# A change to a kernel

A Trainium2 kernel in raw Bass. Each change is traced through the code before it is run; then its result is given, and at the end why.

## The inputs

From the reference program:

~~~python
kernel_name = 'mk_xattn_ffn_d2_seqx_r4_d2b562'
~~~

The reference program's inputs, by name, type and shape:

~~~text
x: float32 [16, 128, 256]
ctx_1024: float32 [16, 128, 256]
L0_xattn_Wq: float32 [256, 256]
L0_xattn_Wk: float32 [256, 256]
L0_xattn_Wv: float32 [256, 256]
L0_xattn_Wo: float32 [256, 256]
L0_ffn_ln1_g: float32 [256]
L0_ffn_ln1_b: float32 [256]
L0_ffn_w1: float32 [1024, 256]
L0_ffn_b1: float32 [1024]
L0_ffn_ln2_g: float32 [1024]
L0_ffn_ln2_b: float32 [1024]
L0_ffn_w2: float32 [256, 1024]
L0_ffn_b2: float32 [256]
L1_xattn_ifgate_w: float32 [16, 768]
L1_xattn_ifgate_b: float32 [16]
L1_xattn_outnorm_w: float32 [256]
L1_ffn_weight: float32 [256, 256]
L1_ffn_gate_w: float32 [8, 256]
L1_ffn_lora_U: float32 [8, 16, 256]
L1_ffn_lora_V: float32 [8, 256, 16]
~~~

## The kernel

This version passes the check below. Parts that the changes do not touch are left out, as marked.

~~~python
from contextlib import ExitStack
import concourse.bass as bass
from concourse import mybir
F32 = mybir.dt.float32
BF16 = mybir.dt.bfloat16
ALU = mybir.AluOpType
ACT = mybir.ActivationFunctionType
AX_X = mybir.AxisListType.X
NB, S, D = 16, 128, 256
KC = D // 128
H0, DH0 = 16, 16
H1, DH1 = 8, 32
F = 1024
FC = F // 128
E, R = 8, 16
ER = E * R
NM = D + ER + E
EPS = 1e-5
# ... lines 19 to 24 stand in the diff
SETS = 3
NG = NB // GP
SETS_STORED = [len(range(i, NG, SETS)) * STORED for i in range(SETS)]
class Turn:
    def __init__(self, b, slot, used):
        self.b, self.slot, self.used = b, slot, used
def peeled(t, n, unroll, stages):
    return [Turn(b, b % unroll, b // unroll) if 0 <= b < n else None for b in range(t, t - stages, -1)]
# ... lines 33 to 35 left out
def done(eng, sem, at, count, per=1, extra=0):
    if isinstance(at.b, int) and per * (at.b + count) + extra <= 0:
        return
    eng.wait_ge(sem, (at.b + count) * per + extra)
class Chain:
    def __init__(self, eng, sem, per):
        self.eng, self.sem, self.per = eng, sem, per
    def start(self, at):
        self.base, self.n = at.b * self.per, 0
    def mark(self, ins):
        self.n += 1
        ins.then_inc(self.sem, 1)
        return self.base + self.n
    def link(self, ins):
        self.eng.wait_ge(self.sem, self.mark(ins))
    def end(self):
        assert self.n == self.per, (self.n, self.per)
def build(nc, A):
    ctx = ExitStack()
    with ctx:
        def sb(name, shape, dt=F32):
            return ctx.enter_context(nc.sbuf_tensor(name, shape, dt))
        def sem(name):
            return ctx.enter_context(nc.semaphore(name))
        scr_q = nc.dram_tensor("scr_q", [NG, PARTS, GP, 128, KC * S], BF16, kind="Internal").ap()
        scr_k = nc.dram_tensor("scr_k", [NG, PARTS, GP, 128, KC * S], BF16, kind="Internal").ap()
        X = sb("X", [128, NB, D])
        CTXT = sb("CTXT", [128, KC, NB * S])
        QT = sb("QT", [128, KC, NB * S])
# ... lines 65 to 72 left out
        ln1g, ln1b, b2r, gain = [rows[:, i * D:(i + 1) * D] for i in range(4)]
        ln2g, ln2b, b1r = [rows[:, 4 * D + i * F:4 * D + (i + 1) * F] for i in range(3)]
        gbias = rows[:, 4 * D + 3 * F:]
        identf = sb("identf", [128, 128]); identb = sb("identb", [128, 128], BF16)
# ... lines 77 to 88 left out
        lnT = [sb(f"lnT{i}", [128, KC, GP * S]) for i in range(2)]
        qpart = [sb(f"qpart{i}", [128, PARTS, GP, KC * S], BF16) for i in range(SETS)]
        kpart = [sb(f"kpart{i}", [128, PARTS, GP, KC * S], BF16) for i in range(SETS)]
        rest = [sb(f"rest{i}", [128, KC * GP * S]) for i in range(2)]
        flatq = QT[:].rearrange("p c t -> p (c t)").bitcast(BF16).rearrange("p (n h t) -> p n h t", n=4, h=H0)
        qst = [sb(f"qst{i}", [128, H0, S], BF16)[:] for i in range(2)] + [flatq[:, i] for i in range(2)]
# ... lines 95 to 101 stand in the diff
        s_wqk = sem("qk_weights_loaded"); s_w = sem("other_weights_loaded")
        s_wvo = sem("vo_weights_loaded"); s_w12 = [sem(f"ffn_weights_loaded{i}") for i in range(2)]
        s_const = sem("constants_ready"); s_cc = sem("constants_chain")
        s_wq = sem("weight_means_chain"); s_tq = sem("ternary_chain"); s_sr = sem("rows_scaled"); s_rows = sem("first_rows_loaded"); s_rows2 = sem("other_rows_loaded")
# ... lines 106 to 108 left out
        p_st = sem("p_stats_chain"); p_ve = sem("p_variance_ready"); p_rs = sem("p_rstd_ready")
        p_ln = sem("p_ln_ready"); p_tr = sem("p_ln_transposed"); p_lnT = sem("p_lnT_ready")
        p_q = sem("p_q_projected"); p_k = sem("p_k_projected"); p_hi = sem("p_hi_ready")
        p_rest = sem("p_rest_ready"); p_mid = sem("p_mid_ready"); p_parts = sem("p_parts_ready"); p_low = sem("p_lo_k_ready")
# ... lines 113 to 118 stand in the diff
        a_y = sem("a_y_ready"); a_t2 = sem("a_y_transposed_back"); a_yT2 = sem("a_y_columns_ready")
        a_o = sem("a_out_projected"); a_x = sem("a_x_updated")
        ctxT_v = A["ctxT"].rearrange("(c p) t -> p c t", p=128)
# ... lines 122 to 125 left out
        gl = 2 * [qst[i].rearrange("p h t -> p (h t)").bitcast(F32) for i in range(2)]
        n2 = 2 * [kst[i].rearrange("p h t -> p (h t)").bitcast(F32) for i in range(2)]
        flat2 = w2f[:].rearrange("p c n -> p (c n)")
        u2 = flat2[:, 0:F]
        h2T = sb("h2T", [128, FC, S], BF16)
        junk = sb("junk", [128, 2])
        t1 = sb("t1", [128, D])
        homes = [buf[:].rearrange("p n j x -> p (n j x)").bitcast(F32) for buf in qpart[0:2] + kpart[0:2]]
        homes += [buf[:].rearrange("p j x -> p (j x)") for buf in lnb]
        u1 = [home[:, i * D:(i + 1) * D] for home in homes for i in range(home.shape[1] // D)]
        hT = sb("hT", [128, KC, S], BF16)
        sm1 = [sb(f"sm1_{i}", [128, 16]) for i in range(2)]
# ... lines 138 to 140 left out
        unit1 = sb("unit1", [128, NB]); least = sb("least", [128, 1])
        mv23 = [sb(f"mv23_{i}", [128, 2, 2]) for i in range(2)]
        nm23 = [sb(f"nm23_{i}", [128, 2]) for i in range(2)]; ve23 = [sb(f"ve23_{i}", [128, 2]) for i in range(2)]
# ... lines 144 to 150 stand in the diff
        b_c2 = sem("b_stats2_chain"); b_c4 = sem("b_stats3_chain"); b_mv = sem("b_ones_placed")
        b_ve = sem("b_variances_ready"); b_rs = sem("b_rstds_ready"); b_sh = sem("b_shifts_ready")
        b_n2 = sem("b_normed_ready"); b_g2 = sem("b_gained_ready"); b_h2 = sem("b_normed2_ready")
# ... lines 154 to 162 left out
        aT = sb("aT", [128, S]); MT = sb("MT", [128, S])
        resg = sb("resg", [128, S])
        part = sb("gpart", [128, PARTS, S], BF16)
        Atok = sb("Atok", [128, NB, H1]); MPARTS = sb("MPARTS", [128, 4, S], BF16)
# ... lines 167 to 188 left out
        nd = sb("nd", [128, D]); xT = sb("xT", [128, KC, S])
# ... lines 190 to 200 left out
        block = ctx.enter_context(nc.Block())
        @block.sync
        def _(sp):
            def load_group(g):
# ... lines 205 to 208 left out
                sp.dma_start(X[:, rows_g, :], x_v[:, rows_g, :]).then_inc(p_x[g % 4], 16)
                sp.dma_start(CTXT[:, :, cols_g], ctxT_v[:, :, cols_g]).then_inc(p_x[g % 4], 16)
            def load_weights(part):
                if part == 0:
                    sp.dma_start(rows[:, 0:4 * D], A["rows"][0:4 * D].partition_broadcast(128)).then_inc(s_rows, 16)
# ... lines 214 to 219 left out
                else:
# ... lines 221 to 223 left out
                    sp.dma_start(gcol[:], A["rows"][4 * D + 3 * F:].unsqueeze(1)).then_inc(s_w, 16)
            def store_parts(g):
                sp.wait_ge(p_low, g + 1)
                sp.wait_ge(p_parts, g + 1)
                for buf, scr in ((qpart, scr_q), (kpart, scr_k)):
                    sp.dma_start(scr[g].rearrange("n j p x -> p (n j) x"),
                                 buf[g % SETS][:].rearrange("p n j x -> p (n j) x")).then_inc(p_stored[g % SETS], 16)
            def load_stacks(at, part=slice(0, 6)):
                done(sp, a_s2, at, -3, 4)
                g = at.b // GP
                sp.wait_ge(p_stored[g % SETS], (g // SETS + 1) * STORED)
# ... lines 235 to 237 left out
                for dst, src in ((q[0:48], qd[:, 0:1].to_broadcast([DH0, 3, H0 * S])), (k[0:48], kd),
                                 (q[48:80], qd[:, 1:2].to_broadcast([DH0, 2, H0 * S])), (k[48:80], kd[:, 0:2]),
                                 (q[80:96], qd[:, 2]), (k[80:96], kd[:, 0]))[part]:
                    sp.dma_start(dst.rearrange("p h t -> p (h t)"), src).then_inc(a_ld[at.slot], 16)
# ... lines 242 to 245 left out
            for g in range(NG):
                if g + 4 < NG:
                    load_group(g + 4)
                if g == NG - 5:
                    sp.dma_start(wvo[:], chunks(A["wvo"])).then_inc(s_wvo, 16)
                store_parts(g)
                if NG - 5 <= g < NG - 1:
                    first = (g - NG + 5) // 2
                    load_stacks(Turn(first, first, 0), (slice(0, 2), slice(2, 6))[(g - NG + 5) % 2])
            for b in (2, 3):
                load_stacks(Turn(b, b, 0))
# ... lines 257 to 263 left out
            def load_c(at):
                done(sp, c_pv, at, -1)
                sp.dma_start(vx2[at.slot % 2][:, :, 0:DH1],
                             A["ctx"][at.b].rearrange("t (h e) -> t h e", h=H1)).then_inc(c_ld[at.slot % 2], 16)
            def store_out(at):
                sp.wait_ge(d_o, at.b + 1)
                sp.dma_start(A["out"][at.b], outb[at.slot % 2]).then_inc(d_st[at.slot % 2], 16)
# ... lines 271 to 278 left out
        @block.gpsimd
        def _(pool):
            n = [0]
            def step(ins):
                n[0] += 1
# ... lines 284 to 289 stand in the diff
                                  pattern=[[-1, 128]], channel_multiplier=1))
            gp.memset(junk[:, 0:2], 0.0).then_inc(s_const, 1)
            pool.wait_ge(s_const, 1)
            def turn_p(f, _ln, _b):
                if f:
# ... lines 295 to 300 stand in the diff
                step(gp.memset(vx[i][:, :, DH0:32], 0.0))
                step(gp.memset(vx[i][:, :, DH0:DH0 + 1], 1.0))
            step(gp.memset(onesf[:], 1.0))
            step(gp.tensor_copy(identb[:], identf[:]))
            gp.memset(junk[:, 0:2], 0.0).then_inc(s_const, 1)
            pool.wait_ge(s_const, 2)
            step(gp.affine_select(out=upper[:], in_=onesf[:], compare_op=ALU.is_ge, fill=0.0, base=0,
                                  pattern=[[1, 128]], channel_multiplier=-1))
            step(gp.memset(maskb[:], 0.0))
            step(gp.affine_select(out=maskb[:], in_=maskb[:], compare_op=ALU.is_ge, fill=-30000.0, base=0,
                                  pattern=[[1, 128]], channel_multiplier=-1))
            step(gp.memset(sel[:], 0.0))
            for k in range(PARTS):
                step(gp.tensor_copy(sel[:, k, :, k, :], identf[:].rearrange("p (b h) -> p b h", b=NB)))
            step(gp.memset(rowsel[:], 0.0))
            for k in range(4):
                v = rowsel[:].rearrange("p (b h) -> p b h", b=4)
                step(gp.affine_select(out=v, in_=v, compare_op=ALU.not_equal, fill=1.0, base=-8 * k,
                                      pattern=[[-32, 4], [-1, H1]], channel_multiplier=1))
            for i in range(2):
                step(gp.memset(vx2[i][:, :, DH1:64], 1.0))
            gp.memset(junk[:, 0:2], 0.0).then_inc(c_z, 1)
            def scale_rows(i):
                row, by = ((b1r, wscale[:, 0:1]), (ln2g, wmean[:, 1:2]), (ln2b, wmean[:, 1:2]))[i]
# ... lines 325 to 337 stand in the diff
            pipeline(pool, NB, 4, 4, turn_a, tail=False)
            def turn_b(tau, _a, _b, p, q, _c, _d, e, _f, _g):
                if q:
# ... lines 341 to 343 left out
                    gp.tensor_tensor(n2[q.slot], n2[q.slot], ln2g, ALU.mult).then_inc(b_g2, 1)
                if p or e:
# ... lines 346 to 351 left out
                    gp.tensor_tensor(rs23[now][:], ve23[was][:], mhalf[:, 0:2], ALU.pow).then_inc(b_rs, 1)
                    pool.wait_ge(b_rs, tau - 1)
                    gp.tensor_tensor(sh23[now][:], nm23[was][:], rs23[now][:], ALU.mult).then_inc(b_sh, 1)
                if q and q.b < NB - 2:
                    pool.wait_ge(b_g2, q.b + 1)
                    gp.tensor_tensor(n2[q.slot], n2[q.slot], ln2b, ALU.add).then_inc(b_h2, 1)
# ... lines 358 to 363 left out
            def turn_cd(_n, _a, b, c, _e, _d):
                if b:
                    pool.wait_ge(c_y, b.b + 1)
                    done(pool, c_x, b, -1)
                    gp.tensor_tensor(hv[b.slot % 2], yc[b.slot % 2][:, :, 0:DH1],
                                     gain.rearrange("p (h e) -> p h e", h=H1), ALU.mult).then_inc(c_yg, 1)
                if c:
# ... lines 371 to 373 left out
                    gp.tensor_tensor(z[:, 3:4], z[:, 2:3], mhalf[:, 0:1], ALU.pow).then_inc(d_p, 1)
                    pool.wait_ge(d_p, c.b + 1)
                    gp.tensor_tensor(z[:, 5:6], z[:, 4:5], z[:, 3:4], ALU.mult).then_inc(d_r, 1)
                if b:
                    pool.wait_ge(c_ms, b.b + 1)
                    gp.tensor_tensor(rr[b.slot % 2][:], ms[b.slot % 2][:], mhalf[:], ALU.pow).then_inc(c_rr, 1)
            pipeline(pool, NB, 4, 6, turn_cd)
        @block.vector
        def _(dve):
# ... lines 383 to 386 left out
            def turn_p(f, a, b, c):
# ... lines 388 to 396 left out
                def part_rest(n):
                    product, flat, r4 = parts(b, n)
                    dve.wait_ge(p_hi, b.b * 2 + n + 1)
                    v.tensor_tensor(r4, product, flat[0], ALU.subtract).then_inc(p_rest, 1)
                if a:
                    dve.wait_ge(p_rs, a.b + 1)
# ... lines 403 to 410 left out
                if f:
                    dve.wait_ge(p_x[f.slot], 32 * (f.used + 1))
# ... lines 413 to 418 left out
                    f_var = c1.mark(v.bn_aggr(mv[f.slot % 2][:, 1, :], st[f.slot % 2][:, 6:12]))
                    dve.wait_ge(p_st, f_var)
                    done(dve, p_rs, f, -1)
                    v.tensor_scalar(ve[f.slot % 2][:], mv[f.slot % 2][:, :, 1], EPS, None, ALU.add).then_inc(p_ve, 1)
# ... lines 423 to 428 left out
            pipeline(dve, NG, 4, 4, turn_p)
# ... lines 430 to 434 left out
            def weight_means():
                dve.wait_ge(s_wtot, 1)
                wlink(v.tensor_scalar(wmean[:], PS[:, 7, 0:2], 1.0 / (D * F), 1e-5, ALU.mult, ALU.max))
                wlink(v.reciprocal(wscale[:], wmean[:]))
                wlink(v.tensor_scalar(least[:], wmean[:, 1:2], 1e-5, None, ALU.mult))
# ... lines 440 to 444 left out
            def ternary_step(step):
                i = step // 3
                w, q = [t[:].rearrange("p c n -> p (c n)") for t in ((w1f, w1q), (w2f, w2q))[i]]
                if step % 3 == 0:
                    tlink(v.tensor_scalar(w, w, wscale[:, i:i + 1], MAGIC, ALU.mult, ALU.add))
                elif step % 3 == 1:
                    tlink(v.tensor_scalar(w, w, MAGIC, -1.0, ALU.subtract, ALU.max))
                else:
                    v.tensor_scalar(q, w, 1.0, None, ALU.min).then_inc(s_tern, 1)
            def sum_weights():
                dve.wait_ge(s_rows, 16)
                dve.wait_ge(s_w, 16 * 4)
# ... lines 457 to 468 stand in the diff
                dve.wait_ge(a_t4, c.b + 1)
                v.reciprocal(rl[:], y4[:, :, DH0]).then_inc(a_rl, 1)
                dve.wait_ge(a_rl, c.b + 1)
                done(dve, a_t2, c, 0)
                v.tensor_tensor(yb[:].rearrange("p (h e) -> p h e", h=H0), y4[:, :, 0:DH0],
                                rl[:].unsqueeze(2).to_broadcast([128, H0, DH0]), ALU.mult).then_inc(a_y, 1)
            def update(c):
                dve.wait_ge(a_o, c.b + 1)
                v.tensor_tensor(X[:, c.b, :], PS[:, 7, 256:512], X[:, c.b, :], ALU.add).then_inc(a_x, 1)
            def ln1_stats(d):
                cl.start(d)
                z = sm1[d.slot % 2]
# ... lines 481 to 509 stand in the diff
                dve.wait_ge(l_c, unit)
# ... lines 511 to 533 stand in the diff
                    sum_weights()
                if c and c.b == NB - 2:
                    hidden(Turn(0, 0, 0))
                if c:
                    update(c)
            def hidden(b):
                if b.b == 0:
                    dve.wait_ge(s_sr, 1)
                if b.b < 2:
                    dve.wait_ge(a_pv, 4 * NB - 2 + 2 * b.b)
                dve.wait_ge(b_m1, b.b + 1)
                done(dve, b_gl, b, -1)
                v.scalar_tensor_tensor(out=hb[b.slot], in0=PS[:, 2:4, :].rearrange("p a n -> p (a n)"),
                                       scalar=unit1[:, b.b:b.b + 1], in1=b1r, op0=ALU.mult, op1=ALU.add).then_inc(b_hb, 1)
            q2 = Chain(dve, b_c2, 2)
            q3 = Chain(dve, b_c3, 2)
            q4 = Chain(dve, b_c4, 2)
            def stats2(b, tau):
# ... lines 552 to 555 left out
                v.bn_stats(z[:, 0:6], gl[b.slot][:, 0:512])
                bn = q2.mark(v.bn_stats(z[:, 6:12], gl[b.slot][:, 512:1024]))
                dve.wait_ge(b_c2, bn)
                take_wait()
                q2.mark(v.bn_aggr(mv23[tau % 2][:, 0, :], z[:, 0:12]))
                q2.end()
            def spreads(b, d, tau):
# ... lines 563 to 568 left out
                for i in range(2):
                    v.tensor_scalar(ve23[tau % 2][:, i:i + 1], mv23[tau % 2][:, i, 1:2], EPS, None, ALU.add)
                    last = v.tensor_scalar(nm23[tau % 2][:, i:i + 1], mv23[tau % 2][:, i, 0:1], -1.0, None, ALU.mult)
                last.then_inc(b_ve, 1)
            def biased(q):
                dve.wait_ge(b_g2, q.b + 1)
                dve.wait_ge(b_h2, q.b)
                v.tensor_tensor(n2[q.slot], n2[q.slot], ln2b, ALU.add).then_inc(b_h2, 1)
            def scale2(c):
# ... lines 578 to 580 left out
                top = q3.mark(v.tensor_reduce(zc[:, 0:1], n2[c.slot], AX_X, ALU.max, apply_absolute_value=True))
                dve.wait_ge(b_c3, top)
                unit = q3.mark(v.tensor_scalar(zc[:, 1:2], zc[:, 0:1], least[:], 1.0 / 127.0, ALU.max, ALU.mult))
# ... lines 584 to 586 left out
            def turn_b(tau, _a, b, _p, q, c, d, _e, _f, _g):
# ... lines 588 to 595 left out
                if d:
# ... lines 597 to 600 left out
                    v.scalar_tensor_tensor(out=X[:, d.b, :], in0=PS[:, 0, 0:256], scalar=sm3[d.slot][:, 1:2], in1=X[:, d.b, :],
                                           op0=ALU.mult, op1=ALU.add).then_inc(b_x, 1)
                    dve.wait_ge(b_x, d.b + 1)
                    take_wait(1)
                    bn = q4.mark(v.bn_stats(zd[:, 0:6], X[:, d.b, :]))
                    dve.wait_ge(b_c4, bn)
                    take_wait(1)
                    q4.mark(v.bn_aggr(mv23[tau % 2][:, 1, :], zd[:, 0:6]))
# ... lines 609 to 615 left out
            first, last, before_last = Turn(0, 0, 0), Turn(NB - 1, 3, 3), Turn(NB - 2, 2, 3)
            normalise(last)
            for i in range(2):
                v.memset(mv23[i][:], 1.0).then_inc(b_mv, 1)
# ... lines 620 to 630 stand in the diff
            def link(ins):
                gn[0] += 1
                ins.then_inc(g, 1)
                dve.wait_ge(g, gn[0])
            dve.wait_ge(g_th, 1)
            v.tensor_scalar(Ig[:], th[:, :, 0:H1], 15.0, None, ALU.mult).then_inc(g_I, 1)
            dve.wait_ge(g_act, 1)
            link(v.tensor_scalar(ug[:], eg[:], 1.0, None, ALU.add))
            v.tensor_scalar(dg[:], ug[:], -1.0, None, ALU.add).then_inc(g_e, 1)
            link(v.reciprocal(invu[:], ug[:]))
            dve.wait_ge(g_e, 1)
            link(v.tensor_tensor(dg[:], eg[:], dg[:], ALU.subtract))
            link(v.tensor_tensor(dg[:], dg[:], invu[:], ALU.mult))
            dve.wait_ge(g_act, 2)
            v.tensor_tensor(spg[:], spg[:], dg[:], ALU.add).then_inc(g_pre, 1)
# ... lines 646 to 648 left out
            v.tensor_scalar(part[:, 0, :], MT[:], -1.0, None, ALU.mult).then_inc(g_m, 1)
            dve.wait_ge(g_m, 1)
            v.scalar_tensor_tensor(out=resg[:], in0=MT[:], scalar=-1.0, in1=part[:, 0, :],
                                   op0=ALU.mult, op1=ALU.subtract).then_inc(g_m, 1)
# ... lines 653 to 655 left out
            v.tensor_tensor(part[:, 2, :], resg[:], part[:, 1, :], ALU.subtract).then_inc(g_m, 1)
            dve.wait_ge(g_pe, 2)
            csum = PS[:, 2, 0:128].rearrange("p (b h) -> p b h", b=NB)
            v.tensor_tensor(Atok[:], csum, Ig[:], ALU.add).then_inc(g_A, 1)
            dve.wait_ge(g_tp, 2)
            link(v.tensor_copy(Mt[:], PS[:, 3, 0:128]))
            v.tensor_tensor(Mt[:], PS[:, 2, 0:128], Mt[:], ALU.subtract).then_inc(g_pre, 1)
            SC1 = float(DH1) ** -0.5
            k1 = Chain(dve, d_c1, 2)
            k2 = Chain(dve, d_c2, 1)
            cc = Chain(dve, c_ch, 5)
            def turn_cd(_n, a, b, c, _e, d):
                def weights(n):
# ... lines 669 to 672 left out
                    v.scalar_tensor_tensor(out=smT[n].rearrange("p (j t) -> p j t", j=4),
                                           in0=PS[:, 2:6, n * 128:(n + 1) * 128], scalar=SC1,
                                           in1=dT[n].rearrange("p (j t) -> p j t", j=4),
                                           op0=ALU.mult, op1=ALU.mult).then_inc(c_sm, 1)
                if d:
# ... lines 678 to 684 left out
                    v.scalar_tensor_tensor(out=gt[:].rearrange("p (e r) -> p e r", e=E),
                                           in0=PS[:, 7, D:D + ER].rearrange("p (e r) -> p e r", e=E),
                                           scalar=ginv[:], in1=eD[:].unsqueeze(2).to_broadcast([128, E, R]),
                                           op0=ALU.mult, op1=ALU.mult).then_inc(d_g, 1)
                    k2.end()
                if a:
                    weights(0)
                    weights(1)
                    if a.b == 0:
                        dve.wait_ge(g_sel, 2)
                        v.tensor_copy(MPARTS[:, 1:4, :], PS[:, 7, 0:3 * S].rearrange("p (g s) -> p g s", g=3)).then_inc(g_MR, 1)
                if c:
                    dve.wait_ge(c_yg, c.b + 1)
                    dve.wait_ge(c_rr, c.b + 1)
                    v.tensor_tensor(hv[c.slot % 2], hv[c.slot % 2],
                                    rr[c.slot % 2][:].unsqueeze(2).to_broadcast([128, H1, DH1]), ALU.mult).then_inc(c_hd, 1)
                if d:
# ... lines 702 to 704 left out
                    v.tensor_tensor(outb[d.slot % 2], PS[:, 7, 0:D], X[:, d.b, :], ALU.add).then_inc(d_o, 1)
                if c:
                    dve.wait_ge(c_hd, c.b + 1)
                    v.tensor_tensor(X[:, c.b, :], hd[c.slot % 2][:], X[:, c.b, :], ALU.add).then_inc(c_x, 1)
# ... lines 709 to 731 left out
                if c:
                    dve.wait_ge(d_c1, c_var)
                    v.tensor_scalar(zc[:, 4:5], zc[:, 0:1], -1.0, None, ALU.mult)
                    v.tensor_scalar(zc[:, 2:3], zc[:, 1:2], EPS, None, ALU.add).then_inc(d_w, 1)
                    k1.end()
                if b:
# ... lines 738 to 745 left out
                    v.scalar_tensor_tensor(out=ms[b.slot % 2][:], in0=den[:, :, 0], scalar=1.0 / DH1, in1=den[:, :, 3],
                                           op0=ALU.mult, op1=ALU.add).then_inc(c_ms, 1)
                    cc.end()
            pipeline(dve, NB, 4, 6, turn_cd)
        @block.scalar
        def _(act):
            s = nc.scalar
            def turn_p(_st, f, b):
                def high(n, ready, bank, buf):
                    act.wait_ge(ready, b.b + 1)
                    flat = [buf[b.b % SETS][:, i].rearrange("p j (c t) -> p j c t", c=KC) for i in range(2)]
                    s.activation(flat[0], PS[:, bank + b.slot % 2, :].rearrange("p (c j t) -> p j c t", c=KC, j=GP),
                                 ACT.Copy).then_inc(p_hi, 1)
                    return flat[1]
                def middle(n, mid):
                    act.wait_ge(p_rest, b.b * 2 + n + 1)
                    s.activation(mid, rest[n][:].rearrange("p (j c t) -> p j c t", j=GP, c=KC), ACT.Copy).then_inc(p_mid, 1)
                if b:
                    if b.b >= SETS:
                        act.wait_ge(p_stored[b.b % SETS], b.b // SETS * STORED)
                    mid_k = high(0, p_k, 4, kpart)
                if f:
                    act.wait_ge(p_tr, f.b + 1)
                    done(act, p_q, f, -1)
                    s.activation(lnT[f.slot % 2][:].rearrange("p c t -> p (c t)"), PS[:, f.slot % 2, :], ACT.Copy).then_inc(p_lnT, 1)
# ... lines 771 to 774 left out
            pipeline(act, NG, 4, 3, turn_p)
            def weight_sum(i):
                act.wait_ge(s_w12[i], 16)
                w, q = ((w1f, w1q), (w2f, w2q))[i]
                s.activation(q[:].rearrange("p c n -> p (c n)"), w[:].rearrange("p c n -> p (c n)"), ACT.Abs,
                             accum_out=wabs[:, i:i + 1]).then_inc(s_wsum, 1)
            act.wait_ge(s_const, 2)
            def columns(a):
# ... lines 783 to 790 stand in the diff
                    act.wait_ge(a_s2, b.b * 4 + hg + 1)
                    done(act, a_pv, b, -1, 4, hg + 1)
                    s.activation(pT[:, hg, :], PS[:, hg % 2, :], ACT.Exp, scale=float(DH0) ** -0.5).then_inc(a_e, 1)
                if b:
                    exp(0)
# ... lines 796 to 819 stand in the diff
                act.wait_ge(b_hb, b.b + 1)
                done(act, b_n2, b, -1)
                s.activation(gl[b.slot], hb[b.slot], ACT.Gelu, scale=wmean[:, 0:1]).then_inc(b_gl, 1)
            def turn_b(tau, a, b, p, _q, c, d, e, f, g):
                if d:
                    act.wait_ge(b_t8, d.b + 1)
                    done(act, b_m2, d, 0)
                    s.activation(h2T[:].rearrange("p c t -> p (c t)"), PS[:, 5:7, :].rearrange("p a n -> p (a n)"),
                                 ACT.Copy, bias=-MAGIC).then_inc(b_h2T, 1)
                if a:
                    columns(a)
                if g:
# ... lines 832 to 834 left out
                    s.activation(PRET[:, g.b * S:(g.b + 1) * S], PS[0:2 * H1, 1, 0:S], ACT.Identity,
                                 scale=1.0, bias=gcol[:, 0:1]).then_inc(b_PRE, 1)
                if c:
# ... lines 838 to 841 left out
                    s.activation(u2, n2[c.slot], ACT.Copy, scale=sm3[c.slot][:, 3:4], bias=MAGIC).then_inc(b_u2, 1)
                if f:
                    act.wait_ge(b_t3, f.b + 1)
                    s.activation(QT[:, :, f.b * S:(f.b + 1) * S], PS[:, 7, 0:256].rearrange("p (c t) -> p c t", c=KC),
                                 ACT.Copy).then_inc(b_QT, 1)
# ... lines 847 to 853 left out
                if e:
                    act.wait_ge(b_sh, tau - 1)
                    done(act, b_t3, e, 0)
                    s.activation(n3[:], X[:, e.b, :], ACT.Identity, scale=rs23[tau % 2][:, 1:2],
# ... lines 858 to 876 left out
            s.activation(MPARTS[:, 0, :], PS[:, 5, 0:S], ACT.Copy).then_inc(g_MP, 1)
            act.wait_ge(g_pre, 2)
            s.activation(EM[:].rearrange("p b h -> p (b h)"), Mt[:], ACT.Exp).then_inc(g_act, 1)
            def turn_cd(n, a, b, c, e, d):
                def exp(half):
                    act.wait_ge(c_arg, n.b * 2 + half + 1)
                    done(act, c_sm, n, -1, 2, half + 1)
                    if n.b == 0 and half == 0:
                        act.wait_ge(g_A, 1)
                    for j in range(4):
                        cols, h = slice(j * 128, (j + 1) * 128), 4 * half + j
                        last = s.activation(dT[half][:, cols], PS[:, half, cols], ACT.Exp, scale=1.0, bias=Atok[:, n.b, h:h + 1])
                    last.then_inc(c_d, 1)
# ... lines 890 to 893 left out
                if b:
# ... lines 895 to 897 left out
                    s.activation(yc[b.slot % 2][:], PS[:, 0, :].rearrange("p (h e) -> p h e", h=H1)[:, :, 0:DH1 + 1],
                                 ACT.Copy).then_inc(c_y, 1)
# ... lines 900 to 902 left out
                if e:
                    act.wait_ge(d_t, e.b + 1)
                    done(act, d_m, e, 0)
                    s.activation(xT[:].rearrange("p c t -> p (c t)"), PS[:, 1, 0:256], ACT.Copy).then_inc(d_xT, 1)
                if d:
                    act.wait_ge(d_gt, d.b + 1)
                    done(act, d_l, d, 0)
                    s.activation(gtT[:], PS[:, 6, 0:128], ACT.Copy).then_inc(d_gT, 1)
                if n:
                    exp(0)
                if a:
                    act.wait_ge(c_pv, a.b + 1)
                    done(act, c_t4, a, 0)
                    s.activation(yTc[:], PS[:, 6, :], ACT.Copy).then_inc(c_yT, 1)
                if n:
                    exp(1)
                if c:
                    act.wait_ge(d_r, c.b + 1)
                    done(act, d_t, c, 0)
                    s.activation(nd[:], X[:, c.b, :], ACT.Identity, scale=smd[c.slot % 2][:, 3:4],
                                 bias=smd[c.slot % 2][:, 5:6]).then_inc(d_n, 1)
            pipeline(act, NB, 4, 6, turn_cd)
        @block.tensor
        def _(pe):
# ... lines 927 to 929 left out
            def turn_p(_st, f, b):
# ... lines 931 to 936 left out
                if b:
                    pe.wait_ge(p_x[b.slot], 32 * (b.used + 1))
                    done(pe, p_rest, b, -1, 2)
                    project(wk, lambda kc: CTXT[:, kc, bass.ds(b.b * GP * S, GP * S)], 4, p_k)
                if f:
                    pe.wait_ge(p_ln, f.b + 1)
                    done(pe, p_lnT, f, -1)
                    for i in range(GP):
                        for c in range(KC):
                            last = t.transpose(PS[:, f.slot % 2, c * 256 + i * S:c * 256 + (i + 1) * S],
                                               lnb[f.slot % 2][:, i, c * 128:(c + 1) * 128], identf[:])
                    last.then_inc(p_tr, 1)
# ... lines 949 to 951 left out
            pipeline(pe, NG, 4, 3, turn_p)
            pe.wait_ge(p_rest, 2 * NG)
            pe.wait_ge(s_const, 2)
            pe.wait_ge(s_wvo, 16)
# ... lines 956 to 961 stand in the diff
                    last = t.transpose(PS[:, 4, i * 128:(i + 1) * 128], u1[a.b][:, i * 128:(i + 1) * 128], identf[:])
                last.then_inc(b_t1, 1)
            def up(a):
                if a.b == 0:
                    pe.wait_ge(a_mx, 4 * NB)
# ... lines 967 to 970 left out
                    for kc in range(KC):
                        last = t.matmul(PS[:, 2 + n, :], hT[:, kc, :], w1q[:, kc, n * 512:(n + 1) * 512],
                                        start=(kc == 0), stop=(kc == KC - 1))
# ... lines 974 to 988 stand in the diff
                        h = 4 * hg + j
                        last = t.matmul(PS[:, 2 + hg % 2, j * 128:(j + 1) * 128], qst[f.slot][0:STACK, h, :],
                                        kst[f.slot][0:STACK, h, :], start=True, stop=True)
                    last.then_inc(a_s1, 1)
                def pv(hg):
                    pe.wait_ge(a_e, b.b * 4 + hg + 1)
                    if hg == 0:
                        pe.wait_ge(a_v, b.b + 1)
                        done(pe, a_yT, b, 0)
                    for j in range(4):
                        h = 4 * hg + j
# ... lines 1000 to 1005 stand in the diff
                    for i in range(4):
                        last = t.transpose(PS[:, 6, i * 128:(i + 1) * 128], yT[:, i * 128:(i + 1) * 128], identf[:])
# ... lines 1008 to 1027 stand in the diff
                    if c.b == 5:
                        pe.wait_ge(s_wsum, 2)
                        t.matmul(PS[:, 7, 0:2], onesf[:], wabs[:], start=True, stop=True).then_inc(s_wtot, 1)
                        pe.wait_ge(s_wq, 1)
                    for i in range(KC):
                        last = t.transpose(PS[:, 7, i * 128:(i + 1) * 128], yb[:, i * 128:(i + 1) * 128], identf[:])
# ... lines 1034 to 1059 stand in the diff
                return t.transpose(PS[:, 7, 256 + b * 16:256 + (b + 1) * 16], PRET[:, b * S:(b + 1) * S], identf[0:16, 0:16])
            def turn_b(a, _b, _p, _q, c, d, _e, f, _g):
                if a:
                    columns(a)
                if f:
# ... lines 1065 to 1068 left out
                    for i in range(KC):
                        last = t.transpose(PS[:, 7, i * 128:(i + 1) * 128], n3[:, i * 128:(i + 1) * 128], identf[:])
# ... lines 1071 to 1080 left out
                if c:
                    if c.b == 0:
                        pe.wait_ge(a_yT, NB)
# ... lines 1084 to 1086 left out
                    for i in range(FC):
                        last = t.transpose(PS[:, 5 + i // 4, (i % 4) * 128:(i % 4 + 1) * 128],
                                           u2[:, i * 128:(i + 1) * 128], identf[:])
                    last.then_inc(b_t8, 1)
                if f:
# ... lines 1092 to 1094 left out
                    for i in range(KC):
                        t.matmul(PS[0:2 * H1, 1, 0:S], wg[:, KC + i, :], CTXT[:, i, f.b * S:(f.b + 1) * S],
# ... lines 1097 to 1119 left out
            t.transpose(PS[:, 3, 0:128], MT[:], identf[:]).then_inc(g_tp, 1)
# ... lines 1121 to 1127 left out
            def turn_cd(n, a, b, _c, e, d):
# ... lines 1129 to 1145 left out
                def exps_read(half):
                    pe.wait_ge(c_d, a.b * 2 + half + 1 if a else 2 * NB)
# ... lines 1148 to 1173 left out
                if d:
                    pe.wait_ge(d_g, d.b + 1)
                    pe.wait_ge(c_yT, b.b + 1 if b else NB)
                    t.transpose(PS[:, 6, 0:128], gt[:], identf[:]).then_inc(d_gt, 1)
# ... lines 1178 to 1227 left out
~~~

## The check

Each version is built for the chip and then run in the instruction-level simulator with its race detector on. The run must end, and the outputs must be finite and agree with the reference within bounds. A version can fail by a data race, a semaphore race, a deadlock, NaN or inf, wrong values, a read of memory that it has not written, or a refusal by the build. The simulator fills memory that was never written with NaN and refuses most reads of bytes that still belong to an earlier tile.

## Change 1, to the kernel above

~~~diff
--- before.py
+++ after.py
@@ -19,6 +19,7 @@
 MAGIC = 12582912.0
 PARTS = 3
 STACK = 6 * DH0
+SHIFT = STACK + 8
 LOADED = 6 * 16
 STORED = 2 * 16
 GP = 2
@@ -95,7 +96,7 @@
         kst = [sb(f"kst{i}", [128, H0, S], BF16)[:] for i in range(2)] + [flatq[:, 2 + i] for i in range(2)]
         vx = [sb(f"vx{i}", [128, H0, 32]) for i in range(2)]
         pT = sb("pT", [128, 4, 512])
-        negm = [sb(f"negm{i}", [128, H0], BF16) for i in range(2)]
+        negm = [sb(f"negm{i}", [128, STACK + 40], BF16) for i in range(2)]
         yT = sb("yT", [128, 512]); rl = sb("rl", [128, H0])
         yb = sb("yb", [128, D]); yT2 = sb("yT2", [128, KC, S])
         PS = ctx.enter_context(nc.psum_tensor("PS", [128, 8, 512], F32))
@@ -113,6 +114,7 @@
         p_stored = [sem(f"p_parts_stored{i}") for i in range(SETS)]
         a_ld = [sem(f"a_stacks_loaded{i}") for i in range(4)]
         a_s1 = sem("a_scores_for_max"); a_mx = sem("a_max_taken")
+        a_nt = sem("a_maxima_turned"); a_bc = sem("a_shift_rows_ready")
         a_s2 = sem("a_scores_shifted"); a_e = sem("a_exp_ready")
         a_pv = sem("a_pv_done"); a_vm = sem("a_v_projected"); a_v = sem("a_v_ready")
         a_yT = sem("a_yT_ready"); a_t4 = sem("a_y_transposed"); a_rl = sem("a_recip_chain")
@@ -144,7 +146,9 @@
         rs23 = [sb(f"rs23_{i}", [128, 2]) for i in range(2)]; sh23 = [sb(f"sh23_{i}", [128, 2]) for i in range(2)]
         n3 = sb("n3", [128, D])
         PRET = w1f[:].rearrange("p c n -> p (c n)")[0:2 * H1, :]
-        l_c = sem("l_chain"); l_w = sem("l_variance_ready"); l_r = sem("l_rstd_ready")
+        l_c = sem("l_chain"); l_w = sem("l_variance_ready"); l_r = sem("l_rstd_ready"); l_p = sem("l_pool_chain")
+        def l_links(b):
+            return 5 * min(b, NB - 2) + 7 * max(0, b - (NB - 2))
         l_u = sem("l_levels_ready"); l_xb = sem("l_residual_biased")
         b_t1 = sem("b_levels_transposed"); b_hT = sem("b_hT_ready")
         b_m1 = sem("b_up_done"); b_hb = sem("b_hidden_ready"); b_gl = sem("b_gelu_ready")
@@ -284,6 +288,10 @@
                 ins.then_inc(s_cc, 1)
                 pool.wait_ge(s_cc, n[0])
             gp = nc.gpsimd
+            def place_ones(i):
+                for half in range(2):
+                    step(gp.tensor_copy(kst[i][STACK:SHIFT, 8 * half:8 * half + 8, :],
+                                        identf[STACK:SHIFT, STACK:SHIFT].unsqueeze(2).to_broadcast([8, 8, S])))
             step(gp.memset(mhalf[:], -0.5))
             step(gp.memset(identf[:], 0.0))
             step(gp.affine_select(out=identf[:], in_=identf[:], compare_op=ALU.not_equal, fill=1.0, base=0,
@@ -295,6 +303,11 @@
                     pool.wait_ge(p_ve, f.b + 1)
                     done(pool, p_ln, f, -1)
                     gp.tensor_tensor(rs[f.slot % 2][:], ve[f.slot % 2][:], mhalf[:, 0:GP], ALU.pow).then_inc(p_rs, 1)
+                    pool.wait_ge(p_rs, f.b + 1)
+                    if f.b < 4:
+                        place_ones(f.b)
+                    elif f.b < 6:
+                        step(gp.memset(negm[f.b - 4][:], 0.0))
             pipeline(pool, NG, 4, 3, turn_p)
             pool.wait_ge(p_rs, NG)
             for i in range(2):
@@ -325,13 +338,33 @@
                 pool.wait_ge(s_rows2, 16)
                 pool.wait_ge(s_wq, 3)
                 gp.tensor_scalar(row, row, by, None, ALU.mult).then_inc(s_sr, 1)
+            def normed(d):
+                z = sm1[d.slot % 2]
+                if d.b == 0:
+                    for i in range(SETS):
+                        pool.wait_ge(p_stored[i], SETS_STORED[i])
+                    pool.wait_ge(p_tr, NG)
+                pool.wait_ge(l_r, d.b + 1)
+                if d.b:
+                    pool.wait_ge(l_p, 3 * d.b)
+                gp.tensor_scalar(t1[:], X[:, d.b, :], z[:, 5:6], z[:, 3:4], ALU.add, ALU.mult).then_inc(l_p, 1)
+                pool.wait_ge(l_p, 3 * d.b + 1)
+                gp.tensor_tensor(t1[:], t1[:], ln1g, ALU.mult).then_inc(l_p, 1)
+                pool.wait_ge(l_p, 3 * d.b + 2)
+                gp.tensor_tensor(u1[d.b], t1[:], ln1b, ALU.add).then_inc(l_p, 1)
             def turn_a(_f, _b, _c, d):
                 if d:
                     z = sm1[d.slot % 2]
                     pool.wait_ge(l_w, d.b + 1)
                     gp.tensor_tensor(z[:, 3:4], z[:, 2:3], mhalf[:, 0:1], ALU.pow).then_inc(l_r, 1)
-                    pool.wait_ge(l_c, d.b * 7 + 4)
+                    if d.b < NB - 2:
+                        normed(d)
+                    else:
+                        pool.wait_ge(l_c, l_links(d.b) + 4)
                     gp.tensor_tensor(X[:, d.b, :], X[:, d.b, :], b2r, ALU.add).then_inc(l_xb, 1)
+                    if d.b < NB - 2:
+                        pool.wait_ge(l_c, l_links(d.b) + 5)
+                        gp.tensor_scalar(u1[d.b], u1[d.b], z[:, 6:7], MAGIC, ALU.mult, ALU.add).then_inc(l_u, 1)
                     if 9 <= d.b < 12:
                         scale_rows(d.b - 9)
             pool.wait_ge(s_rows, 16)
@@ -457,12 +490,15 @@
                 wlink(v.tensor_scalar(gain, gain, 1.0, None, ALU.add))
                 wlink(v.tensor_scalar(wlv[:], wlv[:], 1.0 / R, None, ALU.mult))
                 wlink(v.tensor_tensor(wg[:, KC:2 * KC, :], wg[:, KC:2 * KC, :], wg[:, 2 * KC:3 * KC, :], ALU.add))
-            cl = Chain(dve, l_c, 7)
+            class Links(Chain):
+                def start(self, at):
+                    self.base, self.n, self.per = l_links(at.b), 0, l_links(at.b + 1) - l_links(at.b)
+            cl = Links(dve, l_c, 0)
             def take_max(f, hg):
                 dve.wait_ge(a_s1, f.b * 4 + hg + 1)
                 if hg == 0:
-                    done(dve, a_s2, f, -1, 4)
-                v.tensor_reduce(negm[f.slot % 2][:, 4 * hg:4 * hg + 4], PS[:, 2 + hg % 2, :].rearrange("p (h k) -> p h k", h=4),
+                    done(dve, a_nt, f, -1, 2)
+                v.tensor_reduce(negm[f.slot % 2][:, STACK + 4 * hg:STACK + 4 * hg + 4], PS[:, 2 + hg % 2, :].rearrange("p (h k) -> p h k", h=4),
                                 AX_X, ALU.max, negate=True).then_inc(a_mx, 1)
             def normalise(c):
                 y4 = PS[:, 6, :].rearrange("p (h e) -> p h e", h=H0)
@@ -481,29 +517,31 @@
                 dve.wait_ge(a_x, d.b + 1)
                 done(dve, l_u, d, -1)
                 take_wait()
-                return cl.mark(v.bn_stats(z[:, 8:14], X[:, d.b, :]))
-            def ln1_centre(d, bn):
-                z = sm1[d.slot % 2]
+                bn = cl.mark(v.bn_stats(z[:, 8:14], X[:, d.b, :]))
                 dve.wait_ge(l_c, bn)
                 take_wait()
                 var = cl.mark(v.bn_aggr(z[:, 0:2], z[:, 8:14]))
                 dve.wait_ge(l_c, var)
+                if d.b < NB - 2:
+                    v.tensor_scalar(z[:, 5:6], z[:, 0:1], -1.0, None, ALU.mult)
                 v.tensor_scalar(z[:, 2:3], z[:, 1:2], 1.0 + EPS, EPS * EPS, ALU.mult, ALU.add).then_inc(l_w, 1)
-                if d.b == 0:
-                    dve.wait_ge(s_rows, 16)
-                return cl.mark(v.scalar_tensor_tensor(out=t1[:], in0=X[:, d.b, :], scalar=z[:, 0:1], in1=ln1g,
-                                                      op0=ALU.subtract, op1=ALU.mult))
-            def ln1_scale(d, centred):
+            def ln1_affine(d):
                 z = sm1[d.slot % 2]
-                if d.b == 0:
-                    for i in range(SETS):
-                        dve.wait_ge(p_stored[i], SETS_STORED[i])
-                    dve.wait_ge(p_tr, NG)
+                dve.wait_ge(s_rows, 16)
+                dve.wait_ge(l_p, 3 * (NB - 2))
+                centred = cl.mark(v.scalar_tensor_tensor(out=t1[:], in0=X[:, d.b, :], scalar=z[:, 0:1], in1=ln1g,
+                                                         op0=ALU.subtract, op1=ALU.mult))
                 dve.wait_ge(l_r, d.b + 1)
                 dve.wait_ge(l_c, centred)
                 h1 = cl.mark(v.scalar_tensor_tensor(out=u1[d.b], in0=t1[:], scalar=z[:, 3:4], in1=ln1b,
                                                     op0=ALU.mult, op1=ALU.add))
                 dve.wait_ge(l_c, h1)
+            def ln1_scale(d):
+                z = sm1[d.slot % 2]
+                if d.b < NB - 2:
+                    dve.wait_ge(l_p, 3 * d.b + 3)
+                else:
+                    ln1_affine(d)
                 top = cl.mark(v.tensor_reduce(z[:, 4:5], u1[d.b], AX_X, ALU.max, apply_absolute_value=True))
                 dve.wait_ge(l_c, top)
                 unit = cl.mark(v.tensor_scalar(unit1[:, d.b:d.b + 1], z[:, 4:5], 1e-5, 1.0 / 127.0, ALU.max, ALU.mult))
@@ -511,23 +549,20 @@
                 cl.mark(v.reciprocal(z[:, 6:7], unit1[:, d.b:d.b + 1]))
                 cl.end()
             def turn_a(f, _b, c, d):
+                if d:
+                    ln1_stats(d)
+                if f:
+                    take_max(f, 0)
+                    take_max(f, 1)
                 if c:
                     normalise(c)
                     if c.b == 5:
                         weight_means()
                 if f:
-                    take_max(f, 0)
-                    take_max(f, 1)
-                if d:
-                    bn = ln1_stats(d)
-                if f:
                     take_max(f, 2)
-                if d:
-                    centred = ln1_centre(d, bn)
-                if f:
                     take_max(f, 3)
                 if d:
-                    ln1_scale(d, centred)
+                    ln1_scale(d)
                 if c and 6 <= c.b < 12:
                     ternary_step(c.b - 6)
                 if c and c.b == 12:
@@ -620,11 +655,12 @@
             dve.wait_ge(b_mv, 2)
             stats2(first, 1)
             spreads(first, None, 1)
-            ln1_scale(before_last, ln1_centre(before_last, ln1_stats(before_last)))
+            ln1_stats(before_last)
+            ln1_scale(before_last)
             update(last)
-            centred = ln1_centre(last, ln1_stats(last))
+            ln1_stats(last)
             turn_b(2, *peeled(2, NB, 4, 9))
-            ln1_scale(last, centred)
+            ln1_scale(last)
             for tau in range(3, NB + 8):
                 turn_b(tau, *peeled(tau, NB, 4, 9))
             gn = [0]
@@ -783,8 +819,13 @@
                 act.wait_ge(b_t1, a.b + 1)
                 done(act, b_m1, a, 0)
                 s.activation(hT[:].rearrange("p c t -> p (c t)"), PS[:, 4, 0:256], ACT.Copy, bias=-MAGIC).then_inc(b_hT, 1)
+            def shift_rows(at, half):
+                act.wait_ge(a_nt, 2 * at.b + half + 1)
+                s.activation(qst[at.slot][STACK:SHIFT, 8 * half:8 * half + 8, :],
+                             PS[STACK:SHIFT, 4, 256:384].unsqueeze(1).to_broadcast([8, 8, S]), ACT.Copy).then_inc(a_bc, 1)
             def level(e):
-                act.wait_ge(l_c, e.b * 7 + 7)
+                act.wait_ge(l_c, l_links(e.b + 1))
+                done(act, l_u, e, 0)
                 s.activation(u1[e.b], u1[e.b], ACT.Copy, scale=sm1[e.slot % 2][:, 6:7], bias=MAGIC).then_inc(l_u, 1)
             def turn_a(f, b, c, _d, e):
                 def exp(hg):
@@ -796,24 +837,28 @@
                     exp(1)
                     if b.b == NB - 1:
                         columns(Turn(0, 0, 0))
-                    exp(2)
-                if c:
-                    act.wait_ge(a_t2, c.b + 1)
-                    done(act, a_o, c, 0)
-                    s.activation(yT2[:].rearrange("p c t -> p (c t)"), PS[:, 7, 0:256], ACT.Copy).then_inc(a_yT2, 1)
-                if b:
-                    exp(3)
-                    act.wait_ge(a_pv, b.b * 4 + 4)
-                    done(act, a_t4, b, 0)
-                    s.activation(yT[:], PS[:, 5, :], ACT.Copy).then_inc(a_yT, 1)
                 if f:
                     act.wait_ge(a_vm, f.b + 1)
                     done(act, a_pv, f, -1, 4)
                     s.activation(vx[f.slot % 2][:, :, 0:DH0], PS[:, 4, 0:256].rearrange("p (h e) -> p h e", h=H0),
                                  ACT.Copy).then_inc(a_v, 1)
-                    if f.b in (5, 6):
-                        weight_sum(f.b - 5)
-                if e:
+                if c:
+                    act.wait_ge(a_t2, c.b + 1)
+                    done(act, a_o, c, 0)
+                    s.activation(yT2[:].rearrange("p c t -> p (c t)"), PS[:, 7, 0:256], ACT.Copy).then_inc(a_yT2, 1)
+                if b:
+                    exp(2)
+                    exp(3)
+                if f:
+                    shift_rows(f, 0)
+                    shift_rows(f, 1)
+                if b:
+                    act.wait_ge(a_pv, b.b * 4 + 4)
+                    done(act, a_t4, b, 0)
+                    s.activation(yT[:], PS[:, 5, :], ACT.Copy).then_inc(a_yT, 1)
+                if f and f.b in (5, 6):
+                    weight_sum(f.b - 5)
+                if e and e.b >= NB - 2:
                     level(e)
             pipeline(act, NB, 4, 5, turn_a, tail=False)
             def gelu(b):
@@ -956,6 +1001,7 @@
             def columns(a):
                 if a.b == 0:
                     pe.wait_ge(a_v, NB)
+                    pe.wait_ge(a_bc, 2 * NB)
                 pe.wait_ge(l_u, a.b + 1)
                 done(pe, b_hT, a, 0)
                 for i in range(KC):
@@ -974,15 +1020,21 @@
                 last.then_inc(b_m1, 1)
             def turn_a(f, b, c):
                 def shifted(hg):
-                    pe.wait_ge(a_mx, b.b * 4 + hg + 1)
+                    pe.wait_ge(a_bc, b.b * 2 + hg // 2 + 1)
                     done(pe, a_e, b, 0, 4, hg - 1)
                     for j in range(4):
                         h = 4 * hg + j
-                        block = PS[:, hg % 2, j * 128:(j + 1) * 128]
-                        t.matmul(block, kst[b.slot][0:STACK, h, :], qst[b.slot][0:STACK, h, :], start=True, stop=False)
-                        last = t.matmul(block, negm[b.slot % 2][:, h:h + 1].to_broadcast([128, 128]), identb[:],
-                                        start=False, stop=True)
+                        last = t.matmul(PS[:, hg % 2, j * 128:(j + 1) * 128], kst[b.slot][0:SHIFT, h, :],
+                                        qst[b.slot][0:SHIFT, h, :], start=True, stop=True)
                     last.then_inc(a_s2, 1)
+                def turn_maxima(half):
+                    pe.wait_ge(a_mx, f.b * 4 + 2 * half + 2)
+                    if half == 0:
+                        pe.wait_ge(a_v, f.b + 1)
+                    else:
+                        pe.wait_ge(a_bc, f.b * 2 + 1)
+                    t.matmul(PS[:, 4, 256:384], negm[f.slot % 2][:, 8 * half:8 * half + 128], identb[:],
+                             start=True, stop=True).then_inc(a_nt, 1)
                 def for_max(hg):
                     done(pe, a_mx, f, 0, 4, hg - 1)
                     for j in range(4):
@@ -1000,6 +1052,13 @@
                         last = t.matmul(PS[32 * j:32 * j + 32, 5, hg * 128:(hg + 1) * 128], vx[b.slot % 2][:, h, :],
                                         pT[:, hg, j * 128:(j + 1) * 128], start=True, stop=True)
                     last.then_inc(a_pv, 1)
+                if f:
+                    pe.wait_ge(a_ld[f.slot], LOADED * (f.used + 1))
+                    for_max(0)
+                    for_max(1)
+                if b:
+                    shifted(0)
+                    shifted(1)
                 if c:
                     pe.wait_ge(a_yT, c.b + 1)
                     done(pe, a_y, c, 0)
@@ -1008,20 +1067,16 @@
                     last.then_inc(a_t4, 1)
                     if c.b == NB - 1:
                         up(Turn(1, 1, 0))
-                if f:
-                    pe.wait_ge(a_ld[f.slot], LOADED * (f.used + 1))
-                    for_max(0)
-                    for_max(1)
+                if b and b.b == NB - 1:
+                    columns(Turn(0, 0, 0))
+                if f:
+                    for_max(2)
                     done(pe, a_v, f, 0)
+                    done(pe, a_bc, f, 0, 2)
                     for kc in range(KC):
                         last = t.matmul(PS[:, 4, 0:256], CTXT[:, kc, f.b * S:(f.b + 1) * S], wv[:, kc, :],
                                         start=(kc == 0), stop=(kc == KC - 1))
                     last.then_inc(a_vm, 1)
-                if b:
-                    shifted(0)
-                    shifted(1)
-                    if b.b == NB - 1:
-                        columns(Turn(0, 0, 0))
                 if c:
                     pe.wait_ge(a_y, c.b + 1)
                     done(pe, a_x, c, 0)
@@ -1034,26 +1089,28 @@
                     last.then_inc(a_t2, 1)
                 if b:
                     pv(0)
-                if f:
-                    for_max(2)
-                if b:
                     shifted(2)
-                    pv(1)
                 if f:
                     for_max(3)
                 if b:
                     shifted(3)
                     if b.b == NB - 1:
                         up(Turn(0, 0, 0))
-                    pv(2)
-                if b:
-                    pv(3)
+                    pv(1)
+                if f:
+                    turn_maxima(0)
                 if c:
                     pe.wait_ge(a_yT2, c.b + 1)
                     for kc in range(KC):
                         last = t.matmul(PS[:, 7, 256:512], yT2[:, kc, :], wo[:, kc, :],
                                         start=(kc == 0), stop=(kc == KC - 1))
                     last.then_inc(a_o, 1)
+                if b:
+                    pv(2)
+                if f:
+                    turn_maxima(1)
+                if b:
+                    pv(3)
             pipeline(pe, NB, 4, 3, turn_a, head=8, tail=False)
             def turned(b):
                 pe.wait_ge(b_PRE, b + 1)
~~~

### Trace

1. Hunks in order.
- SHIFT = 104. `negm` grows from [128,16] to [128,136] bf16, two buffers. New semaphores `a_nt`, `a_bc` and `l_p`; `l_links` replaces the factor 7.
- Pool: `place_ones` writes `kst[i][96:104]`, memsets clear `negm`, and `normed` does the LN1 affine through `t1` and `u1`. Pool also makes the levels for d.b < 14.
- DVE: chain `cl` has variable length. `take_max` writes columns 96+4*hg of `negm` and is guarded by `a_nt`. `turn_a` is reordered.
- ACT: `shift_rows` copies PS bank 4, columns 256:384, partitions 96:104, into `qst`. `level` stays only for the last two blocks.
- PE: `shifted` contracts 104 rows in one matmul. `turn_maxima` writes bank 4. `turn_a` is reordered.

2. Algebra of the shift. `place_ones` gives `kst[96+p, 8*half+h', :]` = 1 where p = h'. `turn_maxima(half)` gives PS[m, 256+t] = negm[t, 8*half+m], so partition 96+p holds column 96+8*half+p, which is head 8*half+p. `shift_rows` spreads this row over the eight heads and the ones rows select the right one. Half 1 reads columns 8:136, exactly the width. The values are bf16 already, so the bf16 copy adds no rounding. The values are right if the ordering holds.

3. Who writes the new operands first? Pool runs NG = 8 groups: f.b 0..3 place ones in kst[0..3], and f.b 4 and 5 clear negm[0] and negm[1]. Each goes through `step`, which waits on `s_cc`, and the second `s_const` increment follows. PE holds `pe.wait_ge(s_const, 2)` before `turn_a`, and DVE reaches `take_max` only through `a_s1` from PE. Columns outside 96:112 are zeros, so no NaN enters. The stack DMAs write partitions 0:96 only and miss the new rows. Whether QT has another user in the first phase cannot be read from the printed lines.

4. Legality. The operands start at partition 96 with 8 partitions; GpSimd touches SBUF only; ACT reads PSUM and writes SBUF; PE writes fp32 to a 128-column strip of one bank. `negm` grows by 2 * 240 = 480 bytes per partition, which is small.

5. Bank 4. The V projection uses columns 0:256 and the turned maxima 256:384. `turn_maxima(0)` waits `a_v` >= f+1, so ACT has left the bank. `turn_maxima(1)` waits `a_bc` >= 2f+1, so the first copy has ended. The next projection waits `a_bc` >= 2f. `columns` waits `a_bc` >= 32. The Trainium skill's page on PSUM asks for guarding by bank and quadrant; these waits do so.

6. `negm` ordering, first trip f = 0. PE issues for_max(0), (1), (2), the projection, for_max(3), then turn_maxima(0). for_max(hg) waits `a_mx` >= 4f+hg-1: for hg = 2 that is 1, for hg = 3 it is 2. turn_maxima(0) waits `a_mx` >= 4*0+0+2 = 2, so take_max(0) and take_max(1) have ended. Its weights are `negm[f.slot % 2][:, 8 * half:8 * half + 128]`, columns 0:128. take_max(2) writes `STACK + 8:STACK + 12` = 104:108 and take_max(3) writes 108:112. Both lie inside 0:128.

7. Does anything order those two writes against that read? take_max(2) waits `a_s1` >= 3 and take_max(3) waits `a_s1` >= 4, both signalled by matmuls issued before turn_maxima(0). So the writes do not wait for the read. For the read to wait for them, PE would need `a_mx` >= 3 or 4, directly or through another engine. At f = 0 there is no b or c, and the other wait is `a_v` >= 1. ACT increments that after `a_vm` and, for f = 0, waits on no maximum. No path exists.

8. Middle trip, f = 5, b = 4, c = 3. turn_maxima(0) waits `a_mx` >= 22. Between for_max(3) and it stand shifted(3), with `a_bc` >= 10 and `a_e` >= 18, and pv(1), with `a_e` >= 18. Those belong to block 4. PE's wait on `a_y` for block 3 comes from normalise(3), which DVE issues before take_max(5, 2). None implies `a_mx` >= 23. At f = 15 the wait is 62 against the 64 needed. The overlap is unguarded in every trip.

9. Is the overlap harmless because the result is unused? Columns 104:112 land in PS partitions 104:112, and `shift_rows` reads only 96:104. Half 1 waits for `a_mx` >= 4f+4 and recomputes. The values therefore survive, but the bytes are still read by PE while DVE may write them. LDWEIGHTS reads the whole 128-column operand, so a race on memory exists whatever the result is used for.

10. Reuse of `negm`: take_max(f, 0) waits `a_nt` >= 2(f-1), which covers both turns of block f-2. This closes. The gap is only inside one block.

11. LN1 counts. For d < 14 the chain has bn_stats, bn_aggr, reduce, unit and reciprocal = 5; for 14 and 15 the affine adds 2, giving 7. `l_links(14)` = 70 and `l_links(16)` = 84 match. Pool's `l_p` advances 3 per block, and DVE waits 3d+3 before reading `u1`. Pool's level waits `l_links(d)+5`, after the reciprocal. X is rewritten after `l_p` >= 3d+2, so the read into t1 has ended. ACT's level(14) waits `l_u` >= 14, so the increments of the two engines do not mix.

12. Cycles. In one trip ACT's exp(2) and exp(3) need shifted(2) and shifted(3), both issued before turn_maxima(0). `shift_rows(f, 0)` frees turn_maxima(1), and pv(3) follows, on which yT waits last. PE's output projection needs yT2, issued before exp(2). No cycle appears.

13. Forecast. Algebra, bank 4, the chains and progress hold. The fault is the 128-column weight read in turn_maxima(0), unordered with take_max(2) and take_max(3) from the first block on. The race detector should report it as a data race on `negm`, with the values otherwise sound.

Verdict before the run: it fails with a data race (chance of passing: 7 in 100).

### Result

The version failed with a data race.

~~~text
RaceCondition: Single-core race (core 0)
READ(negm0) without proper synchronization with prior op WRITE(negm0) which is DVE instruction #99, but this READ is only synchronized with DVE instructions through #98.
Prior Instruction I-1136 : DVE TensorReduce wait:S[a_scores_for_max]>=3 out=[dt.bfloat16@negm0_set+104:[[136, 128], [1, 4]]] in=[dt.float32@PS_set+1024:[[4096, 128], [128, 4], [1, 128]]] op=AluOpType.max axis=AxisListType.X negate=True  update:S[a_max_taken]++1
Current Instruction I-4477 :  PE Matmult wait:S[a_v_ready]>=1 out=[dt.float32@PS_set+2304:[[4096, 128], [1, 128]]] in=[dt.bfloat16@identb_set:[[128, 128], [1, 128]], dt.bfloat16@negm0_set:[[136, 128], [1, 128]]] start_tensor_calc=True stop_tensor_calc=True tile_size=(128, 128) tile_position=(0, 0)  update:S[a_maxima_turned]++1
~~~

## Trying a fix

Step 7 found this: PE I-4477, turn_maxima(0) at f = 0, reads negm0 columns 0:128, unordered with DVE I-1136, take_max(0, 2), writing 104:108. The weight read must follow all four maxima, so its `a_mx` wait must reach 4f + 4, covering 108:112 too.

~~~diff
--- before.py
+++ after.py
@@ -1029,5 +1029,5 @@
                     last.then_inc(a_s2, 1)
                 def turn_maxima(half):
-                    pe.wait_ge(a_mx, f.b * 4 + 2 * half + 2)
+                    pe.wait_ge(a_mx, f.b * 4 + 4)
                     if half == 0:
                         pe.wait_ge(a_v, f.b + 1)
~~~

Both turns now start after take_max(f, 3), so no write of the block can meet the 128-column read. The new risk is a cycle: take_max(f, 3) needs for_max(3) and normalise(c), whose transposes PE issues before turn_maxima(0), so none appears. No space or count changes. What remains is a second race that the first one hid, perhaps in the new Pool work or the reordered turns. Chance of passing: 84 in 100.

The patched version passed the check.

The pass confirms that a wait of 4f + 4 closes the reported pair and that no other fault showed in the simulator; the patched version was not run on a chip. It cures the fault: the wait is exactly what a read of columns 0:128 needs. It gives up the overlap of turn_maxima(0) with take_max 2 and 3, whose columns half 0 does not use. A slice ending at column 104 for half 0 would be another place to mend.

## Why change 1 failed

The message names a read that is not ordered after an earlier write of the same bytes. The rule that decides the case: a read of bytes that another engine writes must be ordered with that write, directly or through another engine, whether the result is used or not. Before the change, `negm[b.slot % 2][:, h:h + 1]` read one column per head, and `b.b * 4 + hg + 1` counted the maximum that wrote it.

On a chip the values would probably stand (not run). By the Trainium skill's TensorE page a matmul is `lhsT.T @ rhs`, so an unfinished weight column can reach only its own output partition, and `shift_rows` reads `PS[STACK:SHIFT, 4, 256:384]`, partitions 96:104.

The trace in hindsight. The forecast before the first run was right. Steps 6 and 7 decided it, and the message names that pair in block 0. The recounts of step 8 (22, 10, 18, and 62 against 64) and step 11 (5 and 7 links, 70 and 84) hold. The patched version keeps the bank 4 waits, the `l_p` and `l_links` counts and the engine orders of steps 5, 10, 11 and 12, so its pass supports them in the simulator. It also supports what step 3 left open, which rested on left-out lines: no other user of QT disturbed the run.

To carry over. When a matmul's weight slice is widened so that wanted columns land on chosen partitions, compare every column it reads, unused ones included, with the writes that are ordered before or after the read. Where a write inside the slice is ordered neither way, narrow the slice so that it leaves those bytes out, or order the read and that write.
